# Layer-1 attention stage: head 0's row maxima split into four query chunks and interleaved with its score steps

A Trainium2 kernel in raw Bass, reviewed for correctness before it was run.

## The reference

~~~python
import numpy as np
import jax
import jax.numpy as jnp
def _softmax(x, axis=-1):
    return jax.nn.softmax(x, axis=axis)
def _gelu(x):
    return jax.nn.gelu(x, approximate=True)
def _silu(x):
    return jax.nn.silu(x)
def _sigmoid(x):
    return jax.nn.sigmoid(x)
def _layernorm(x, axis=-1, eps=1e-05):
    m = jnp.mean(x, axis=axis, keepdims=True)
    v = jnp.var(x, axis=axis, keepdims=True)
    return (x - m) / jnp.sqrt(v + eps)
def _scatter_add(tgt, idx, src, axis=0):
    return tgt.at[idx].add(src)
def _segment_sum(src, seg, n):
    return jax.ops.segment_sum(src, seg, n)
kernel_name = 'mk_prb_d2_jaxref_r8_bea230'
def setup_inputs(seed: int=0):
    np.random.seed(seed)
    _w = jnp.asarray
    def _L0_attn_setup():
        import jax, jax.numpy as jnp
        import numpy as np
        ALPHA = 1.2
        A = 1.0
        BANDWIDTH = 1.0
        D_INTRINSIC = 2
        SPHERE_RADIUS = 1.0
        NUM_HEADS = 16
        HIDDEN = 128
        HEAD_DIM = HIDDEN // NUM_HEADS
        EPS = 1e-07
        def _l2norm(t):
            n = jnp.sqrt(jnp.sum(t * t, axis=-1, keepdims=True))
            return t / jnp.maximum(n, 1e-12)
        key = jax.random.key(seed)
        k1, k2, k3, k4, k5 = jax.random.split(key, 5)
        B, S = (2, 256)
        scale = 0.02
        return {'x': jax.random.normal(k1, (B, S, HIDDEN), dtype=jnp.float32), 'w_qkv': jax.random.normal(k2, (3 * HIDDEN, HIDDEN), dtype=jnp.float32) * scale, 'b_qkv': jnp.zeros((3 * HIDDEN,), dtype=jnp.float32), 'w_out': jax.random.normal(k3, (HIDDEN, HIDDEN), dtype=jnp.float32) * scale, 'b_out': jnp.zeros((HIDDEN,), dtype=jnp.float32)}
    _L0_attn_in = _L0_attn_setup()
    def _L0_ffn_setup():
        import jax, jax.numpy as jnp
        import numpy as np
        DIM = 128
        HIDDEN = 384
        SCALE = 1.0 / 127.0
        def _dequant(w_int, dtype):
            return w_int.astype(dtype) * jnp.asarray(SCALE, dtype)
        key = jax.random.key(seed)
        k_x, k_g, k_u, k_d = jax.random.split(key, 4)
        x = jax.random.normal(k_x, (4, 256, DIM), dtype=jnp.float32)
        w_gate = jax.random.randint(k_g, (HIDDEN, DIM), -127, 128, dtype=jnp.int32)
        w_up = jax.random.randint(k_u, (HIDDEN, DIM), -127, 128, dtype=jnp.int32)
        w_down = jax.random.randint(k_d, (DIM, HIDDEN), -127, 128, dtype=jnp.int32)
        return {'x': x, 'w_gate': w_gate, 'w_up': w_up, 'w_down': w_down}
    _L0_ffn_in = _L0_ffn_setup()
    def _L1_attn_setup():
        import jax, jax.numpy as jnp
        import numpy as np
        B, N, D = (4, 256, 128)
        H, HD = (16, 64)
        MAX_SEQ = 512
        INNER = H * HD
        def _rope_tables(n, head_dim):
            inv_freq = 1.0 / 10000.0 ** (jnp.arange(0, head_dim, 2, dtype=jnp.float32) / head_dim)
            pos = jnp.arange(n, dtype=jnp.float32)
            ang = pos[:, None] * inv_freq[None, :]
            return (jnp.sin(ang), jnp.cos(ang))
        key = jax.random.key(seed)
        ks = jax.random.split(key, 5)
        s = 0.02
        return {'x': jax.random.normal(ks[0], (B, N, D), dtype=jnp.float32), 'ln_gamma': jnp.ones((D,), jnp.float32), 'ln_beta': jnp.zeros((D,), jnp.float32), 'w_qkv': jax.random.normal(ks[1], (D, 3 * INNER), dtype=jnp.float32) * s, 'w_out': jax.random.normal(ks[2], (INNER, D), dtype=jnp.float32) * s, 'b_out': jnp.zeros((D,), jnp.float32)}
    _L1_attn_in = _L1_attn_setup()
    def _L1_ffn_setup():
        import jax, jax.numpy as jnp
        import numpy as np
        D_IN, D_HID = (128, 512)
        def _ternary(key, shape):
            return jax.random.randint(key, shape, -1, 2).astype(jnp.float32)
        def _tlin(x, w, s):
            return jnp.einsum('bsi,oi->bso', x, w) * s
        key = jax.random.key(seed)
        ks = jax.random.split(key, 12)
        inv = lambda fan: 1.0 / np.sqrt(fan).astype(np.float32)
        return {'x': jax.random.normal(ks[0], (4, 256, D_IN), dtype=jnp.float32), 'w1_w': _ternary(ks[1], (D_HID, D_IN)), 'w1_s': jax.random.uniform(ks[2], (D_HID,), dtype=jnp.float32) * inv(D_IN), 'w2_w': _ternary(ks[3], (D_HID, D_IN)), 'w2_s': jax.random.uniform(ks[4], (D_HID,), dtype=jnp.float32) * inv(D_IN), 'h1_w': _ternary(ks[5], (D_HID, D_HID)), 'h1_s': jax.random.uniform(ks[6], (D_HID,), dtype=jnp.float32) * inv(D_HID), 'h2_w': _ternary(ks[7], (D_HID, D_HID)), 'h2_s': jax.random.uniform(ks[8], (D_HID,), dtype=jnp.float32) * inv(D_HID), 'w3_w': _ternary(ks[9], (D_IN, D_HID)), 'w3_s': jax.random.uniform(ks[10], (D_IN,), dtype=jnp.float32) * inv(D_HID)}
    _L1_ffn_in = _L1_ffn_setup()
    _d = {'L0_attn_x': _L0_attn_in['x'], 'L0_attn_w_qkv': _L0_attn_in['w_qkv'], 'L0_attn_b_qkv': _L0_attn_in['b_qkv'], 'L0_attn_w_out': _L0_attn_in['w_out'], 'L0_attn_b_out': _L0_attn_in['b_out'], 'L0_ffn_w_gate': _L0_ffn_in['w_gate'], 'L0_ffn_w_up': _L0_ffn_in['w_up'], 'L0_ffn_w_down': _L0_ffn_in['w_down'], 'L1_attn_ln_gamma': _L1_attn_in['ln_gamma'], 'L1_attn_ln_beta': _L1_attn_in['ln_beta'], 'L1_attn_w_qkv': _L1_attn_in['w_qkv'], 'L1_attn_w_out': _L1_attn_in['w_out'], 'L1_attn_b_out': _L1_attn_in['b_out'], 'L1_ffn_w1_w': _L1_ffn_in['w1_w'], 'L1_ffn_w1_s': _L1_ffn_in['w1_s'], 'L1_ffn_w2_w': _L1_ffn_in['w2_w'], 'L1_ffn_w2_s': _L1_ffn_in['w2_s'], 'L1_ffn_h1_w': _L1_ffn_in['h1_w'], 'L1_ffn_h1_s': _L1_ffn_in['h1_s'], 'L1_ffn_h2_w': _L1_ffn_in['h2_w'], 'L1_ffn_h2_s': _L1_ffn_in['h2_s'], 'L1_ffn_w3_w': _L1_ffn_in['w3_w'], 'L1_ffn_w3_s': _L1_ffn_in['w3_s']}
    _x0 = _d['L0_attn_x']
    _d['L0_attn_x'] = jax.random.normal(jax.random.fold_in(jax.random.key(seed), 1), (1, 2048, 128), dtype=_x0.dtype)
    del _x0
    return _d
def reference(L0_attn_x, L0_attn_w_qkv, L0_attn_b_qkv, L0_attn_w_out, L0_attn_b_out, L0_ffn_w_gate, L0_ffn_w_up, L0_ffn_w_down, L1_attn_ln_gamma, L1_attn_ln_beta, L1_attn_w_qkv, L1_attn_w_out, L1_attn_b_out, L1_ffn_w1_w, L1_ffn_w1_s, L1_ffn_w2_w, L1_ffn_w2_s, L1_ffn_h1_w, L1_ffn_h1_s, L1_ffn_h2_w, L1_ffn_h2_s, L1_ffn_w3_w, L1_ffn_w3_s):
    def _L0_attn_ref(x, w_qkv, b_qkv, w_out, b_out):
        import jax, jax.numpy as jnp
        import numpy as np
        ALPHA = 1.2
        A = 1.0
        BANDWIDTH = 1.0
        D_INTRINSIC = 2
        SPHERE_RADIUS = 1.0
        NUM_HEADS = 16
        HIDDEN = 128
        HEAD_DIM = HIDDEN // NUM_HEADS
        EPS = 1e-07
        def _l2norm(t):
            n = jnp.sqrt(jnp.sum(t * t, axis=-1, keepdims=True))
            return t / jnp.maximum(n, 1e-12)
        B, S, H = x.shape
        qkv = x @ w_qkv.T + b_qkv
        q, k, v = jnp.split(qkv, 3, axis=-1)
        to_heads = lambda t: t.reshape(B, S, NUM_HEADS, HEAD_DIM).transpose(0, 2, 1, 3)
        q = _l2norm(to_heads(q))
        k = _l2norm(to_heads(k))
        v = to_heads(v)
        cos = jnp.einsum('bhsd,bhtd->bhst', q, k)
        g_dist = jnp.arccos(jnp.clip(cos, -1.0 + EPS, 1.0 - EPS)) * SPHERE_RADIUS
        attn_score = (1.0 + g_dist / BANDWIDTH ** 0.5) ** (-D_INTRINSIC - ALPHA)
        n_r = jnp.sum(attn_score, axis=-1)
        n_c = jnp.sum(attn_score, axis=-2)
        k_tilde = (n_r ** (-A))[..., :, None] * attn_score * (n_c ** (-A))[..., None, :]
        probs = k_tilde / jnp.maximum(jnp.sum(k_tilde, axis=-1, keepdims=True), 1e-12)
        out = jnp.einsum('bhst,bhtd->bhsd', probs, v)
        out = out.transpose(0, 2, 1, 3).reshape(B, S, H)
        return out @ w_out.T + b_out
    def _L0_ffn_ref(x, w_gate, w_up, w_down):
        import jax, jax.numpy as jnp
        import numpy as np
        DIM = 128
        HIDDEN = 384
        SCALE = 1.0 / 127.0
        def _dequant(w_int, dtype):
            return w_int.astype(dtype) * jnp.asarray(SCALE, dtype)
        wg = _dequant(w_gate, x.dtype)
        wu = _dequant(w_up, x.dtype)
        wd = _dequant(w_down, x.dtype)
        gate = jnp.einsum('bsd,hd->bsh', x, wg)
        up = jnp.einsum('bsd,hd->bsh', x, wu)
        h = jax.nn.silu(gate) * up
        return jnp.einsum('bsh,dh->bsd', h, wd)
    def _L1_attn_ref(x, ln_gamma, ln_beta, w_qkv, w_out, b_out):
        import jax, jax.numpy as jnp
        import numpy as np
        B, N, D = (4, 256, 128)
        H, HD = (16, 64)
        MAX_SEQ = 512
        INNER = H * HD
        def _rope_tables(n, head_dim):
            inv_freq = 1.0 / 10000.0 ** (jnp.arange(0, head_dim, 2, dtype=jnp.float32) / head_dim)
            pos = jnp.arange(n, dtype=jnp.float32)
            ang = pos[:, None] * inv_freq[None, :]
            return (jnp.sin(ang), jnp.cos(ang))
        b, n, d = x.shape
        mu = jnp.mean(x, axis=-1, keepdims=True)
        var = jnp.var(x, axis=-1, keepdims=True)
        xn = (x - mu) / jnp.sqrt(var + 1e-05) * ln_gamma + ln_beta
        qkv = xn @ w_qkv
        q, k, v = jnp.split(qkv, 3, axis=-1)
        def to_heads(t):
            return t.reshape(b, n, H, HD).transpose(0, 2, 1, 3)
        q, k, v = (to_heads(q), to_heads(k), to_heads(v))
        sin, cos = _rope_tables(n, HD)
        sin = sin[None, None]
        cos = cos[None, None]
        half = HD // 2
        def rotate(t):
            t1, t2 = (t[..., :half], t[..., half:])
            return jnp.concatenate([t1 * cos - t2 * sin, t2 * cos + t1 * sin], axis=-1)
        qr, kr = (rotate(q), rotate(k))
        scale = HD ** (-0.5)
        scores = jnp.einsum('bhid,bhjd->bhij', qr, kr) * scale
        probs = jax.nn.softmax(scores, axis=-1)
        out = jnp.einsum('bhij,bhjd->bhid', probs, v)
        out = out.transpose(0, 2, 1, 3).reshape(b, n, INNER)
        return out @ w_out + b_out
    def _L1_ffn_ref(x, w1_w, w1_s, w2_w, w2_s, h1_w, h1_s, h2_w, h2_s, w3_w, w3_s):
        import jax, jax.numpy as jnp
        import numpy as np
        D_IN, D_HID = (128, 512)
        def _ternary(key, shape):
            return jax.random.randint(key, shape, -1, 2).astype(jnp.float32)
        def _tlin(x, w, s):
            return jnp.einsum('bsi,oi->bso', x, w) * s
        h = jax.nn.silu(_tlin(x, w1_w, w1_s)) * _tlin(x, w2_w, w2_s)
        h = jax.nn.gelu(_tlin(h, h1_w, h1_s), approximate=False)
        h = jax.nn.gelu(_tlin(h, h2_w, h2_s), approximate=False)
        return _tlin(h, w3_w, w3_s)
    x = L0_attn_x
    xn = _layernorm(x, axis=-1)
    x = x + _L0_attn_ref(xn, L0_attn_w_qkv, L0_attn_b_qkv, L0_attn_w_out, L0_attn_b_out) + _L0_ffn_ref(xn, L0_ffn_w_gate, L0_ffn_w_up, L0_ffn_w_down)
    xn = _layernorm(x, axis=-1)
    x = x + _L1_attn_ref(xn, L1_attn_ln_gamma, L1_attn_ln_beta, L1_attn_w_qkv, L1_attn_w_out, L1_attn_b_out) + _L1_ffn_ref(xn, L1_ffn_w1_w, L1_ffn_w1_s, L1_ffn_w2_w, L1_ffn_w2_s, L1_ffn_h1_w, L1_ffn_h1_s, L1_ffn_h2_w, L1_ffn_h2_s, L1_ffn_w3_w, L1_ffn_w3_s)
    return x
_drawn_inputs = setup_inputs
def setup_inputs(seed=0):
    import zlib
    import numpy as np
    out = dict(_drawn_inputs(seed))
    spreads = {'L0_attn_b_qkv': (0.0, 0.1),
     'L0_attn_b_out': (0.0, 0.1),
     'L1_attn_ln_gamma': (1.0, 0.2),
     'L1_attn_ln_beta': (0.0, 0.1),
     'L1_attn_b_out': (0.0, 0.1)}
    factors = {}
    for name, (base, spread) in spreads.items():
        noise = np.random.default_rng([zlib.crc32(name.encode()), seed]).standard_normal(out[name].shape)
        drawn = base * np.exp(spread * noise) if base else spread * noise
        out[name] = jnp.asarray(drawn.astype(out[name].dtype))
    for name, factor in factors.items():
        out[name] = (out[name] * factor).astype(out[name].dtype)
    return out
~~~

## The kernel before

This version passed the check below.

Parts that the change does not touch are left out, as marked.

~~~python
from contextlib import ExitStack
import math
import concourse.bass as bass
from concourse import mybir
ALU = mybir.AluOpType
ACT = mybir.ActivationFunctionType
AX = mybir.AxisListType
F32 = mybir.dt.float32
BF16 = mybir.dt.bfloat16
F16 = mybir.dt.float16
I32 = mybir.dt.int32
P = 128
S = 2048
D = 128
NT = S // P
BANK = 512
NCH = S // BANK
H = 16
HD0 = D // H
F0 = 384
M0 = F0 // P
DEQ = 1.0 / 127.0
NPART = 3
KST = NPART * NPART * HD0
NRM = 4
GEXP = -3.2
HALF_PI = math.pi / 2
NL = 5
GQK = 16.0
G4 = GQK ** 4
NMON = HD0 * (HD0 + 1) // 2
KM = 3 * NMON + 3
F_ROWS = (1.0, -100.125 / 256.0, 521.5 / 256.0)
K_POLY = (-2.1846223063749584, 3.418558850654099, 5.138217388621812, 36.4915944782492, 0.04828310725080549)
VC = 32
HD1 = 64
INNER = H * HD1
F1 = 512
M1 = F1 // P
QS = 16.0
MROW = 2048.0
SM = 1.0 / (math.sqrt(HD1) * QS * QS)
SC = BANK
NS = S // SC
TS = SC // P
VW = 2 * HD1 + 2
VN = 2 * HD1 + 1
OW = BANK // 2
NPR = 8
NHL = 8
def stage_project0(nc, io, sb):
    v0, base, ident, ident_b, qkn = sb["v0"], sb["base"], sb["ident"], sb["ident_b"], sb["qkn"]
    with ExitStack() as ctx:
        def t(name, shape, dt=F32):
            return ctx.enter_context(nc.sbuf_tensor(name, shape, dt))
        def sem(name):
            return ctx.enter_context(nc.semaphore(name))
# ... lines 58 to 81 left out
        psT = ctx.enter_context(nc.psum_tensor("psT0", [P, 2, BANK], F32))
        psQ = ctx.enter_context(nc.psum_tensor("psQ0", [P, 2, BANK], F32))
        psG = ctx.enter_context(nc.psum_tensor("psG0", [P, 2, BANK], F32))
        psU = ctx.enter_context(nc.psum_tensor("psU0", [P, 2, BANK], F32))
# ... lines 86 to 101 left out
        with nc.Block() as block:
            @block.sync
            def _(sp):
                sp.dma_start(x_in[:, :, :], io["x"].rearrange("a (n p) d -> p (a n) d", p=P)).then_inc(x_loaded, 16)
                sp.dma_start(ident[:, :], io["ident"]).then_inc(wq_loaded, 16)
                sp.dma_start(w_qkv[:, :], io["w_qkv0_t"]).then_inc(wq_loaded, 16)
                sp.dma_start(b_qkv[:, :], io["b_qkv0"].partition_broadcast(P)).then_inc(wq_loaded, 16)
# ... lines 109 to 120 left out
            def _(eng):
# ... lines 122 to 132 left out
                link(last)
                eng.tensor_scalar(var[:, :], mv[:, :, 1], 1e-5, None, ALU.add).then_inc(var_ready, 1)
                eng.wait_ge(sd_ready, 1)
                link(eng.reciprocal(tmp[:, :], sd[:, :]))
# ... lines 137 to 156 left out
                groups = qkn[:, :, :].rearrange("p n (g d) -> p (n g) d", d=HD0)
                eng.tensor_reduce(n2[:, :], groups, AX.X, ALU.add).then_inc(n2_ready, 1)
                eng.wait_ge(nrm_ready, 1)
                link(eng.tensor_scalar(nrm[:, :], nrm[:, :], 1e-30, None, ALU.max))
# ... lines 161 to 298 left out
def stage_attention0(nc, io, sb):
    v0, attn0, ident, fac = sb["v0"], sb["attn0"], sb["ident"], sb["fac"]
    two = sb["base"][:, :, :].rearrange("p n d -> p (n d)")
    S_MIN = math.sqrt(1.0 - (1.0 - 2.0 ** -23) ** 2)
    G_MAX = 1.0 / (1.0 + S_MIN)
    B1, K1, K2, K3, KA = K_POLY
    NQ = NT - NL
    RA = 4
    GROUPS = (0, NL, NL + 4, NL + 7, NT - 2, NT - 1, NT)
    NG = len(GROUPS) - 1
    NM0 = 2 * NT
    NCU = 2 * NQ
    PAIRS = tuple(range(0, NL, 2)) + (NL,)
    NSG = len(PAIRS) - 1
    RAISE, FOLD, CLOSE = range(3)
# ... lines 314 to 322 left out
    NRING = R1 + 2 * len(wide)
    RS = NRING - 4
# ... lines 325 to 343 left out
    ROOT_US, CHUNK_US, PRODUCT_US, LOAD_US, LAG_US = 0.954, 0.625, 4.35, 1.3, 2.0
# ... lines 345 to 359 left out
    with ExitStack() as ctx:
        def t(name, shape, dt=F32):
            return ctx.enter_context(nc.sbuf_tensor(name, shape, dt))
        def sem(name):
            return ctx.enter_context(nc.semaphore(name))
# ... lines 365 to 375 left out
        m_ps = ctx.enter_context(nc.psum_tensor("m_ps", [P, 2, 2 * BANK], F32))
        r_ps = ctx.enter_context(nc.psum_tensor("r_ps", [P, 2, BANK], F32))
        o_ps = ctx.enter_context(nc.psum_tensor("o_ps", [P, BANK], F32))
        t_ps = ctx.enter_context(nc.psum_tensor("t_ps", [P, 4, P], F32))
# ... lines 380 to 401 left out
        with nc.Block() as block:
            @block.sync
            def _(sp):
                def load(h):
                    for i in range(NPART):
                        for j in range(NPART):
                            row = HD0 * (NPART * j + i)
                            sp.dma_start(qst[row:row + HD0, :], io["parts"][i, 0, h, :, :]).then_inc(stacks_loaded, 16)
                            sp.dma_start(kst[row:row + HD0, :], io["parts"][j, 1, h, :, :]).then_inc(stacks_loaded, 16)
                load(0)
                with sp.Fori(1, H) as h:
# ... lines 413 to 447 left out
            def _(eng):
# ... lines 449 to 451 left out
                eng.memset(vh[:, :, HD0 + 1:HD0 + 2], 1.0)
                eng.tensor_copy(ident_h[:, :], ident[:, :]).then_inc(const_ready, 1)
                def stack(h, x):
                    eng.wait_ge(fac_turned, 2 * h + x + 1)
                    eng.tensor_scalar(mst[:, x, :], st_ps[x][0:KM, :], -1.0 if x else 1.0, None, ALU.mult)\
                       .then_inc(mst_ready, 1)
                def raised(h, j):
                    at = u_at(j)
                    w = width(at)
                    for i in range(S // w):
# ... lines 462 to 465 left out
                        eng.scalar_tensor_tensor(out=u, in0=u, scalar=-B1 * S_MIN * G4, in1=slot(at + i),
                                                 op0=ALU.max, op1=ALU.subtract).then_inc(ring_read, 1)
                def folded(h, j):
                    at = v_at(j)
# ... lines 470 to 510 left out
                def finish_rows(h):
# ... lines 512 to 519 left out
                    eng.wait_ge(rows_done, h * 5 + 2)
                    eng.tensor_scalar(quad[:, :, :, 1:2], total, 1e-12, None, ALU.max).then_inc(rows_done, 1)
                    eng.wait_ge(rows_done, h * 5 + 3)
                    eng.reciprocal(left, quad[:, :, :, 1:2]).then_inc(rows_done, 1)
# ... lines 524 to 530 left out
                    last.then_inc(attn_ready, 1)
                def head(h, first=False, last=False):
                    for j in range(RA):
                        raised(h, j)
# ... lines 535 to 571 left out
            def _(eng):
# ... lines 573 to 584 left out
                def theta(h, g):
# ... lines 586 to 591 left out
                    eng.activation(wt[:, k:k + many, :], wt[:, k:k + many, :], ACT.Ln, bias=theta_bias[:, 0:1],
                                   scale=-2.0 if k >= NQ else -KA / (G4 * G4 * G4 * GQK * GQK)).then_inc(ln_done, 1)
                def score(h, p):
                    k = tile_of(p)
# ... lines 596 to 624 left out
            def _(eng):
# ... lines 626 to 644 left out
                def ring(h, r, last=False):
# ... lines 646 to 656 left out
                    else:
                        free = R1 if r == R1 + 2 else r - 2 if r <= RS + 1 else r - 4 if r < RS + 3 else RS + 1
                        eng.wait_ge(ring_read, NRING * h + (RS if r == RS else free))
                    if RS < r < RS + 3 and not last:
                        eng.wait_ge(mst_ready, 2 * (h + 1) + r - RS)
# ... lines 662 to 672 left out
                def weigh(h, p):
                    k = tile_of(p)
                    eng.wait_ge(vh_ready, NT * (h + 1) + p + 1)
                    if p == 0 and not (isinstance(h, int) and h == 0):
                        eng.wait_ge(o_copied, h)
                    for c in range(NCH):
# ... lines 679 to 681 left out
                def turn(h):
                    eng.wait_ge(o_copied, h + 1)
                    for j in range(4):
                        mm = eng.transpose(t_ps[:, j, :], o_sb[:, cols(j)], ident[:, :])
                    mm.then_inc(o_turned, 1)
                def start(h):
# ... lines 688 to 690 left out
                    ring(h, 1)
                def head(h, first=False, last=False):
                    done = 2
                    for g in range(NM0):
                        if g >= 2:
                            square(h, g)
                        if g == 8 and not first:
                            weigh(h - 1, NT - 1)
                        for r in range(done, ring_to[g]):
                            ring(h, r)
                        done = max(done, ring_to[g])
                    for r in range(done, RS):
                        ring(h, r)
                        if r == s_at(2) and not first:
                            turn(h - 1)
                    if not last:
                        for x in range(2):
                            turn_factors(h + 1, x)
# ... lines 709 to 716 left out
                    for p in range(GROUPS[1], GROUPS[3]):
                        weigh(h, p)
                    if not last:
                        start(h + 1)
                    for p in range(GROUPS[3], NT - 1):
# ... lines 722 to 727 left out
                start(0)
                head(0, first=True)
                with eng.Fori(1, H - 1) as h:
                    head(h)
                head(H - 1, last=True)
                weigh(H - 1, NT - 1)
                turn(H - 1)
def norm_on_vector(eng, link, src, dst, stats, mv, var, sd, tmp, var_ready, sd_ready, n):
# ... lines 736 to 740 left out
    link(last)
    eng.tensor_scalar(var[:, :], mv[:, :, 1], 1e-5, None, ALU.add).then_inc(var_ready, 1)
    eng.wait_ge(sd_ready, n)
    link(eng.reciprocal(tmp[:, :], sd[:, :]))
    link(eng.tensor_tensor(tmp[:, :], tmp[:, :], var[:, :], ALU.mult))
    link(eng.tensor_tensor(tmp[:, :], tmp[:, :], sd[:, :], ALU.add))
    link(eng.reciprocal(tmp[:, :], tmp[:, :]))
    link(eng.tensor_scalar(tmp[:, :], tmp[:, :], 2.0, None, ALU.mult))
    for k in range(NT):
        last = eng.tensor_scalar(dst[:, k, :], src[:, k, :], mv[:, k, 0:1], tmp[:, k:k + 1],
                                 ALU.subtract, ALU.mult)
    link(last)
def stage_project1(nc, io, sb):
    base, attn0, ident, xn2T, xn = sb["base"], sb["attn0"], sb["ident"], sb["xn2T"], sb["xn2"]
    HB = 8
    HALF = HD1 // 2
    with ExitStack() as ctx:
        def t(name, shape, dt=F32):
            return ctx.enter_context(nc.sbuf_tensor(name, shape, dt))
        def sem(name):
            return ctx.enter_context(nc.semaphore(name))
# ... lines 762 to 770 left out
        ra, rb = t("ra", [P, 2, BANK]), t("rb", [P, 2, BANK])
        hl = t("hl", [P, 2, 2 * H, 2, HD1], F16)
        v_st = t("v_st", [P, 2, H, 4, VW], F16)
        stg = t("stg1", [P, 2, 2 * H, BANK], F16)
        psA = ctx.enter_context(nc.psum_tensor("psA1", [P, 2, BANK], F32))
        psR = ctx.enter_context(nc.psum_tensor("psR1", [P, 4, BANK], F32))
        psB = ctx.enter_context(nc.psum_tensor("psB1", [P, 2, 2 * BANK], F16))
# ... lines 778 to 790 left out
        last_stored = sem("last_stored")
        with nc.Block() as block:
            @block.sync
            def _(sp):
# ... lines 795 to 798 left out
                for k in range(NT):
                    if k % 4 == 3 and k < NT - 1:
                        n_ = k // 4
                        sp.wait_ge(v_low, 2 * k + 2)
# ... lines 803 to 823 left out
            def _(eng):
# ... lines 825 to 829 left out
                eng.wait_ge(weights_loaded, 16 * 6)
                eng.tensor_copy(ident_h[:, :], ident[:, :])
                eng.memset(v_st[:, :, :, :, HD1:HD1 + 1], QS)
                eng.memset(v_st[:, :, :, :, VN:VW], 0.0)
                link(eng.tensor_tensor(base[:, :, :], base[:, :, :],
# ... lines 835 to 871 left out
                for k in range(NT):
# ... lines 873 to 879 left out
                    for b in range(2):
                        eng.wait_ge(v_high, 2 * k + b + 1)
                        vv = v_st[:, k // 4 % 2, b * HB:(b + 1) * HB, k % 4, :]
                        eng.scalar_tensor_tensor(out=vv[:, :, HD1 + 1:VN],
                                                 in0=psA[:, b, :].rearrange("p (h e) -> p h e", h=HB), scalar=QS,
                                                 in1=vv[:, :, 0:HD1], op0=ALU.mult, op1=ALU.subtract)\
                           .then_inc(v_low, 1)
            @block.scalar
            def _(eng):
# ... lines 889 to 906 left out
                def high_v(k, b):
                    eng.wait_ge(qkv_ps, 6 * k + 5 + b)
                    if k == 8 or k == 12:
                        eng.wait_ge(v_stored[k // 4 % 2], 16)
                    eng.activation(v_st[:, k // 4 % 2, b * HB:(b + 1) * HB, k % 4, 0:HD1],
                                   psA[:, b, :].rearrange("p (h e) -> p h e", h=HB), ACT.Copy, scale=QS)\
                       .then_inc(v_high, 1)
                def stage(k, g):
                    eng.wait_ge(hl_ps, 4 * k + g + 1)
                    if k % 4 == 0 and k >= 8:
                        eng.wait_ge(qk_stored[k // 4 % 2], 32 * (k // 8))
                    eng.activation(stg[:, k // 4 % 2, g * HB:(g + 1) * HB, k % 4 * P:(k % 4 + 1) * P],
# ... lines 919 to 942 left out
            def _(eng):
                def turn(src, i):
                    for g in range(NCH):
                        if 4 * i + g >= 2:
                            eng.wait_ge(taken, 4 * i + g - 1)
                        for j in range(4):
                            mm = eng.transpose(psA[:, g % 2, j * P:(j + 1) * P], src[:, 4 * g + j, :], ident[:, :])
                        mm.then_inc(turned, 1)
                eng.wait_ge(weights_loaded, 16 * 6)
# ... lines 952 to 963 left out
                def qkv(k, b):
                    if k >= 1:
                        if b < 4:
                            eng.wait_ge(rope_read, 4 * (k - 1) + b + 1)
                        else:
                            eng.wait_ge(v_low, 2 * (k - 1) + b - 3)
                    dst = psR[:, b, :] if b < 4 else psA[:, b - 4, :]
                    eng.matmul(dst, xaT[:, k * P:(k + 1) * P], w_qkv[:, b * BANK:(b + 1) * BANK],
                               start=True, stop=True).then_inc(qkv_ps, 1)
# ... lines 973 to 988 left out
                        if more:
                            qkv(k + 1, b)
                        if b >= 1:
                            turn_halves(k, b - 1)
                    if more:
                        qkv(k + 1, 4)
                        qkv(k + 1, 5)
                    turn_halves(k, 3)
def stage_attention1(nc, io, sb):
    attn1, ident = sb["attn1"], sb["ident"]
    KP = NT // 2
    STEPS = NS * KP
    NMX = NT * NCH
    MX0, MX1 = 2, STEPS - 5
    mx_at = [min(NMX, max(0, -(-NMX * (i - MX0) // (MX1 - MX0)))) for i in range(STEPS + 1)]
    LOW, SUM = 2, 4
    LV = 4
    with ExitStack() as ctx:
        def t(name, shape, dt=F32):
            return ctx.enter_context(nc.sbuf_tensor(name, shape, dt))
        def sem(name):
            return ctx.enter_context(nc.semaphore(name))
        qa, qb = t("qa", [P, 2, S], F16), t("qb", [P, 2, S], F16)
        ka, kb = t("ka", [P, 2, S], F16), t("kb", [P, 2, S], F16)
        vh = t("vh1", [P, 2, NT, VW], F16)
        pr = t("pr", [P, NPR, 2, SC])
        hi, lo = t("hi", [P, NHL, 2, SC], F16), t("lo", [P, NHL, 2, SC], F16)
        mx4, mx = t("mx4", [P, NT, NCH]), t("mx", [P, NT])
        mrow = t("mrow", [NT, P], F16)
        sums, rden = t("sums", [P, TS, VN]), t("rden", [P, TS])
        s_ps = ctx.enter_context(nc.psum_tensor("s_ps", [P, 2, 2, SC], F32))
        pv_ps = ctx.enter_context(nc.psum_tensor("pv_ps", [P, 2, BANK], F32))
        mx_ps = ctx.enter_context(nc.psum_tensor("mx_ps", [P, 2, BANK], F32))
        const_ready, loaded, mrow_loaded = sem("const_ready"), sem("loaded_d"), sem("mrow_loaded")
        mx_done, mx_taken, mx_ready = sem("mx_done"), sem("mx_taken"), sem("mx_ready")
        mt_ps, mt_copied = sem("mt_ps"), sem("mt_copied")
        s_done, exp_done, hi_done = sem("s_done"), sem("exp_done"), sem("hi_done")
        lo_vector, lo_gpsimd = sem("lo_vector"), sem("lo_gpsimd")
        pv_done = sem("pv_done1")
        sums_taken, div_ready, attn_ready = sem("sums_taken"), sem("div_ready"), sem("attn_ready1")
        rest_loaded, v_loaded = sem("rest_loaded"), sem("v_loaded")
        def head(g, par):
            return 2 * g + par
        def on_vector(i):
            return i % LV == LV - 1
        def wait_low(eng, h, i):
            if on_vector(i):
                eng.wait_ge(lo_vector, STEPS // LV * (h + 1) + i // LV + 1)
            else:
                eng.wait_ge(lo_gpsimd, STEPS // LV * (LV - 1) * (h + 1) + i // LV * (LV - 1) + i % LV + 1)
        def low(eng, h, i, lo_done):
            eng.wait_ge(hi_done, STEPS * h + i + 1)
            eng.wait_ge(pv_done, STEPS * (h + 2) + i + 1 - NHL)
            eng.tensor_tensor(lo[:, i % NHL, :, :], pr_slot(i), hi[:, i % NHL, :, :],
                              ALU.subtract).then_inc(lo_done, 1)
        def pr_slot(i):
            return pr[:, i % NPR, :, :]
        with nc.Block() as block:
            @block.sync
            def _(sp):
                def load(g, par):
                    h = head(g, par)
                    sp.wait_ge(s_done, STEPS * (h + 1))
                    q, k = io["qk1"][0], io["qk1"][1]
                    for dst, src, sem_ in ((qa[:, par, :], q[h, :, :], loaded),
                                           (ka[0:HD1, par, :], k[h, 0:HD1, :], loaded),
                                           (ka[HD1:P, par, :], k[h, 0:HD1, :], loaded),
                                           (qb[0:HD1, par, :], q[h, 0:HD1, :], rest_loaded),
                                           (kb[0:HD1, par, :], k[h, HD1:P, :], rest_loaded)):
                        sp.dma_start(dst, src).then_inc(sem_, 16)
                    sp.wait_ge(pv_done, STEPS * (h + 1))
                    sp.dma_start(vh[:, par, :, :].rearrange("p n e -> p (n e)"),
                                 io["v1"][h, :, :, :].rearrange("p n e -> p (n e)")).then_inc(v_loaded, 16)
                def maxima(g, par):
                    sp.wait_ge(mt_copied, head(g, par) + 2)
                    sp.dma_start(qb[HD1:HD1 + 1, par, :].rearrange("a (n t) -> a n t", t=P),
                                 mrow[:, :]).then_inc(mrow_loaded, 16)
                with sp.Fori(0, H // 2) as g:
                    for par in range(2):
                        load(g, par)
                        maxima(g, par)
                for dst, src in ((sb["w1"][:, :], io["w1_t"]), (sb["w2"][:, :], io["w2_t"]),
                                 (sb["sc"][:, 0, :], io["w1_s"]), (sb["sc"][:, 1, :], io["w2_s"]),
                                 (sb["sc"][:, 2, :], io["h1_s"]), (sb["sc"][:, 3, :], io["h2_s"]),
                                 (sb["h1"][:, :, :], io["h1_t"].rearrange("(k p) o -> p k o", p=P))):
                    sp.dma_start(dst, src).then_inc(sb["weights2_loaded"], 16)
            @block.vector
            def _(eng):
                for par in range(2):
                    last = eng.memset(kb[HD1:HD1 + 1, par, :], MROW)
                last.then_inc(const_ready, 1)
                def reduce_bank(h, q):
                    eng.wait_ge(mx_done, NMX * h + q + 1)
                    eng.tensor_reduce(mx4[:, q // NCH, q % NCH:q % NCH + 1], mx_ps[:, q % 2, :], AX.X, ALU.max)\
                       .then_inc(mx_taken, 1)
                def maxima(h):
                    eng.wait_ge(mx_taken, NMX * (h + 1) + 2)
                    eng.tensor_reduce(mx[:, :], mx4[:, :, :], AX.X, ALU.max).then_inc(mx_ready, 1)
                def row(h):
                    eng.wait_ge(mt_ps, h + 1)
                    eng.wait_ge(mrow_loaded, 16 * h + 16)
                    eng.tensor_scalar(mrow[:, :], mx_ps[0:NT, 0, 0:P], -1.0 / MROW, None, ALU.mult)\
                       .then_inc(mt_copied, 1)
                def take(h, c):
                    n_ = NS * h + c
                    eng.wait_ge(sums_taken, n_ + 2)
                    eng.reciprocal(rden[:, :].unsqueeze(2), sums[:, :, HD1:HD1 + 1])
                    eng.tensor_tensor(sums[:, :, 0:HD1], sums[:, :, 0:HD1], sums[:, :, HD1 + 1:VN], ALU.add)\
                       .then_inc(div_ready, 1)
                    eng.wait_ge(div_ready, n_ + 1)
                    eng.tensor_tensor(attn1[:, c * TS:(c + 1) * TS, bass.ds(h * HD1, HD1)], sums[:, :, 0:HD1],
                                      rden[:, :].unsqueeze(2).to_broadcast([P, TS, HD1]), ALU.mult)\
                       .then_inc(attn_ready, 1)
                def one(g, par, first=False, last=False):
                    h = head(g, par)
                    for i in range(STEPS):
                        if not last:
                            for q in range(mx_at[i], mx_at[i + 1]):
                                reduce_bank(h + 1, q)
                            if i == MX1:
                                maxima(h + 1)
                            if i == MX1 + 2:
                                row(h + 1)
                        if i % KP == SUM and not (first and i == SUM):
                            take(h - 1 if i == SUM else h, (i // KP - 1) % NS)
                        if (i >= LOW or not first) and on_vector(i - LOW):
                            low(eng, h, i - LOW, lo_vector)
                    if last:
                        for i in range(STEPS - LOW, STEPS):
                            if on_vector(i):
                                low(eng, h, i, lo_vector)
                        take(h, NS - 1)
                for q in range(NMX):
                    reduce_bank(0, q)
                maxima(0)
                row(0)
                one(0, 0, first=True)
                one(0, 1)
                with eng.Fori(1, H // 2 - 1) as g:
                    one(g, 0)
                    one(g, 1)
                one(H // 2 - 1, 0)
                one(H // 2 - 1, 1, last=True)
            @block.gpsimd
            def _(eng):
                with eng.Fori(0, H) as h:
                    for i in range(STEPS):
                        if not on_vector(i):
                            low(eng, h, i, lo_gpsimd)
            @block.scalar
            def _(eng):
                eng.preload_act_table(ACT.Exp)
                def high(h, i):
                    eng.wait_ge(exp_done, STEPS * h + i + 3)
                    eng.wait_ge(pv_done, STEPS * (h + 2) + i + 1 - NHL)
                    eng.activation(hi[:, i % NHL, :, :], pr_slot(i), ACT.Copy).then_inc(hi_done, 1)
                def take(h, c):
                    eng.wait_ge(attn_ready, NS * h + c + 1)
                    eng.wait_ge(pv_done, STEPS * (h + 2) + (c + 1) * KP)
                    eng.activation(sums[:, :, :].rearrange("p (b j) e -> p b j e", b=2),
                                   pv_ps[:, :, :].rearrange("p b (j e) -> p b j e", e=OW)[:, :, :, 0:VN],
                                   ACT.Copy).then_inc(sums_taken, 1)
                def one(h, first=False, last=False):
                    for i in range(STEPS):
                        eng.wait_ge(s_done, STEPS * (h + 2) + i + 1)
                        wait_low(eng, h, i - NPR)
                        eng.activation(pr_slot(i), s_ps[:, i % 2, :, :], ACT.Exp, scale=SM).then_inc(exp_done, 1)
                        if i % KP == SUM and not (first and i == SUM):
                            take(h - 1 if i == SUM else h, (i // KP - 1) % NS)
                        if i >= 1 or not first:
                            high(h, i - 1)
                    if last:
                        high(h, STEPS - 1)
                        take(h, NS - 1)
                one(0, first=True)
                with eng.Fori(1, H - 1) as h:
                    one(h)
                one(H - 1, last=True)
            @block.tensor
            def _(eng):
                def mx_bank(h, par, q):
                    if q == 0:
                        eng.wait_ge(loaded, 16 * 3 * (h + 1))
                        eng.wait_ge(mt_copied, h + 1)
                    eng.wait_ge(mx_taken, NMX * h + q + 1)
                    j, c = q // NCH, q % NCH
                    eng.matmul(mx_ps[:, q % 2, :], qa[:, par, j * P:(j + 1) * P],
                               ka[:, par, c * BANK:(c + 1) * BANK], start=True, stop=True).then_inc(mx_done, 1)
                def mx_turn(h):
                    eng.wait_ge(rest_loaded, 16 * 2 * (h + 1))
                    eng.wait_ge(mx_ready, h + 1)
                    eng.transpose(mx_ps[0:NT, 0, 0:P], mx[:, :], ident[:, :]).then_inc(mt_ps, 1)
                def scores(h, par, i):
                    if i == 0:
                        eng.wait_ge(mrow_loaded, 16 * (h + 2))
                    eng.wait_ge(exp_done, STEPS * h + i + 1)
                    c, kp = i // KP, i % KP
                    w = slice(c * SC, (c + 1) * SC)
                    for n_ in range(2):
                        k = 2 * kp + n_
                        eng.matmul(s_ps[:, i % 2, n_, :], ka[:, par, k * P:(k + 1) * P], qa[:, par, w],
                                   start=True, stop=False)
                        mm = eng.matmul(s_ps[:, i % 2, n_, :], kb[0:HD1 + 1, par, k * P:(k + 1) * P],
                                        qb[0:HD1 + 1, par, w], start=False, stop=True)
                    mm.then_inc(s_done, 1)
                def weigh(h, par, i):
                    c, kp = i // KP % NS, i % KP
                    if i == 0:
                        eng.wait_ge(v_loaded, 16 * (h + 1))
                    if kp == 0:
                        eng.wait_ge(sums_taken, NS * h + c + 1)
                    wait_low(eng, h, i)
                    for n_ in range(2):
                        k = 2 * kp + n_
                        for j in range(TS):
                            for half, cols in ((hi, VN), (lo, HD1 + 1)):
                                mm = eng.matmul(pv_ps[:, j // 2, j % 2 * OW:j % 2 * OW + cols],
                                                half[:, i % NHL, n_, j * P:(j + 1) * P], vh[:, par, k, 0:cols],
                                                start=(k == 0 and j % 2 == 0 and half is hi),
                                                stop=(k == NT - 1 and half is lo), skip_group_check=True)
                    mm.then_inc(pv_done, 1)
                def one(g, par, first=False, last=False):
                    h = head(g, par)
                    for i in range(STEPS):
                        q0, q1 = (mx_at[i], mx_at[i + 1]) if not last else (0, 0)
                        for q in range(q0, min(q0 + 1, q1)):
                            mx_bank(h + 1, 1 - par, q)
                        if i + 1 < STEPS:
                            scores(h, par, i + 1)
                        elif not last:
                            scores(h + 1, 1 - par, 0)
                        for q in range(q0 + 1, q1):
                            mx_bank(h + 1, 1 - par, q)
                        if i == MX1 + 1 and not last:
                            mx_turn(h + 1)
                        if i >= SUM or not first:
                            weigh(h, par if i >= SUM else 1 - par, i - SUM)
                    if last:
                        for i in range(STEPS - SUM, STEPS):
                            weigh(h, par, i)
                eng.sem_inc(pv_done, 2 * STEPS)
                eng.sem_inc(lo_vector, STEPS // LV)
                eng.sem_inc(lo_gpsimd, STEPS - STEPS // LV)
                eng.sem_inc(s_done, 2 * STEPS)
                eng.sem_inc(mx_taken, 2)
                eng.sem_inc(mt_copied, 1)
                eng.sem_inc(exp_done, 2)
                eng.sem_inc(sums_taken, 1)
                eng.sem_inc(attn_ready, 1)
                eng.sem_inc(mrow_loaded, 16)
                eng.wait_ge(const_ready, 1)
                for q in range(NMX):
                    mx_bank(0, 0, q)
                mx_turn(0)
                scores(0, 0, 0)
                one(0, 0, first=True)
                one(0, 1)
                with eng.Fori(1, H // 2 - 1) as g:
                    one(g, 0)
                    one(g, 1)
                one(H // 2 - 1, 0)
                one(H // 2 - 1, 1, last=True)
def stage_output(nc, io, sb):
    base, attn1, xn2T, ident = sb["base"], sb["attn1"], sb["xn2T"], sb["ident"]
    MO = INNER // P
    with ExitStack() as ctx:
        def t(name, shape, dt=F32):
            return ctx.enter_context(nc.sbuf_tensor(name, shape, dt))
        def sem(name):
            return ctx.enter_context(nc.semaphore(name))
# ... lines 1259 to 1265 left out
        psG = ctx.enter_context(nc.psum_tensor("psG1", [P, 2, BANK], F32))
        psU = ctx.enter_context(nc.psum_tensor("psU1", [P, 2, BANK], F32))
        psH = ctx.enter_context(nc.psum_tensor("psH1", [P, 2, BANK], F32))
        psO = ctx.enter_context(nc.psum_tensor("psO1", [P, 2, BANK], F32))
# ... lines 1270 to 1277 left out
        NM = NCH * M1
        with nc.Block() as block:
            @block.sync
            def _(sp):
# ... lines 1282 to 1292 left out
            def _(eng):
# ... lines 1294 to 1317 left out
                def turn(k):
                    for b in range(2):
                        if k >= 1:
                            eng.wait_ge(aT_ready, 2 * (k - 1) + b + 1)
                        for j in range(4):
                            mm = eng.transpose(psU[:, b, j * P:(j + 1) * P],
                                               attn1[:, k, (4 * b + j) * P:(4 * b + j + 1) * P], ident[:, :])
                        mm.then_inc(turned, 1)
                turn(0)
# ... lines 1327 to 1382 left out
def program(nc, io):
    with ExitStack() as ctx:
        def keep(stack, name, shape, dt=F32):
            return stack.enter_context(nc.sbuf_tensor(name, shape, dt))
        sb = dict(ident=keep(ctx, "ident", [P, P]), base=keep(ctx, "base", [P, NT, D]))
        two = keep(ctx, "two", [P, 2, S])
        sb |= dict(xn2T=two[:, 0, :], xn2=two[:, 1, :].rearrange("p (n d) -> p n d", n=NT),
                   qkn=two[:, :, :].rearrange("p a (n d) -> p (a n) d", n=NT // 2))
        with ExitStack() as layer0:
            sb |= dict(ident_b=keep(layer0, "ident_b", [P, P], BF16), v0=keep(layer0, "v0", [P, NT, D]),
# ... lines 1393 to 1395 left out
                       weights1_loaded=layer0.enter_context(nc.semaphore("weights1_loaded")))
            sb["attn0"] = sb["v0"]
            with ExitStack() as pairs:
                sb |= dict(mono_x=keep(pairs, "mono_x", [P, 2, NT, HD0]), mono_p=keep(pairs, "mono_p", [P, 2, NT, NMON]),
                           fac=keep(pairs, "fac", [P, 2, NT, KM], F16),
                           mono=pairs.enter_context(nc.semaphore("mono")),
                           mono_ready=pairs.enter_context(nc.semaphore("mono_ready")),
                           base_stored=pairs.enter_context(nc.semaphore("base_stored")))
# ... lines 1404 to 1406 left out
        with ExitStack() as layer1:
            sb |= dict(attn1=keep(layer1, "attn1", [P, NT, INNER]), w1=keep(layer1, "w1", [P, F1]),
                       w2=keep(layer1, "w2", [P, F1]), sc=keep(layer1, "sc", [P, 4, M1]),
                       h1=keep(layer1, "h1", [P, M1, F1]),
                       weights2_loaded=layer1.enter_context(nc.semaphore("weights2_loaded")))
            stage_attention1(nc, io, sb)
            stage_output(nc, io, sb)
def kernel(**inputs):
    import numpy as _np
    import concourse.bacc as _bacc
    from concourse.bass_utils import run_bass_kernel_spmd as _run
    a = {k: _np.asarray(v) for k, v in inputs.items()}
    half = HD1 // 2
    freq = (_np.float32(1.0) / _np.float32(10000.0) ** (_np.arange(0, HD1, 2, dtype=_np.float32)
                                                        / _np.float32(HD1))).astype(_np.float32)
    ang = _np.arange(S, dtype=_np.float32)[:, None] * freq[None, :]
    cos_t = (QS * _np.cos(ang)).astype(_np.float32)
    sin_t = (QS * _np.sin(ang)).astype(_np.float32)
    ins = {
        "x": a["L0_attn_x"],
        "ident": _np.eye(P, dtype=_np.float32),
        "cos_t": cos_t,
        "sin_t": _np.stack([-sin_t, sin_t], axis=1),
# ... lines 1430 to 1449 left out
    for name, v in ins.items():
        v = _np.ascontiguousarray(v)
        arrays[f"in_{name}"] = v
        io[name] = nc.dram_tensor(f"in_{name}", v.shape, mybir.dt.from_np(v.dtype), kind="ExternalInput").ap()
    io["parts"] = nc.dram_tensor("parts_dram", (NPART, 2, H, HD0, S), BF16).ap()
    io["base"] = nc.dram_tensor("base_dram", (P, NT * D), F32).ap()
    io["qk1"] = nc.dram_tensor("qk1", (2, H, P, S), F16).ap()
    io["v1"] = nc.dram_tensor("v1", (H, P, NT, VW), F16).ap()
    io["out"] = nc.dram_tensor("out", (1, S, D), F32, kind="ExternalOutput").ap()
# ... lines 1459 to 1462 left out
~~~

## The change

Before the change, all 64 bank products and reductions for head 0's row maxima ran before its first score step, with nothing to hide them. The new version computes only the first 512-query chunk up front (16 banks). It then spreads the other 48 banks of head 0 and all 64 of head 1 over the first 27 steps of the first pass. Each chunk gets its own reduction, transpose, scaled row and DMA into `qb`, and the semaphore thresholds of later heads move up by the three extra rounds.

~~~diff
--- before.py
+++ after.py
@@ -1000,8 +1000,13 @@
     STEPS = NS * KP
     NMX = NT * NCH
     MX0, MX1 = 2, STEPS - 5
     mx_at = [min(NMX, max(0, -(-NMX * (i - MX0) // (MX1 - MX0)))) for i in range(STEPS + 1)]
+    NQ1 = NMX // NS
+    FIRST = [4] * (NS * 4 - 4) + [5] * 4 + [4] * 11
+    first_at = [NQ1 + sum(FIRST[:i]) for i in range(STEPS + 1)]
+    TURN0 = [4 * c for c in range(1, NS)]
+    assert first_at[MX1] == 2 * NMX and all(first_at[4 * c] == NQ1 * (c + 1) for c in range(NS))
     LOW, SUM = 2, 4
     LV = 4
     with ExitStack() as ctx:
         def t(name, shape, dt=F32):
@@ -1059,12 +1064,22 @@
                     sp.wait_ge(pv_done, STEPS * (h + 1))
                     sp.dma_start(vh[:, par, :, :].rearrange("p n e -> p (n e)"),
                                  io["v1"][h, :, :, :].rearrange("p n e -> p (n e)")).then_inc(v_loaded, 16)
                 def maxima(g, par):
-                    sp.wait_ge(mt_copied, head(g, par) + 2)
+                    sp.wait_ge(mt_copied, head(g, par) + NS + 1)
                     sp.dma_start(qb[HD1:HD1 + 1, par, :].rearrange("a (n t) -> a n t", t=P),
                                  mrow[:, :]).then_inc(mrow_loaded, 16)
-                with sp.Fori(0, H // 2) as g:
+                def first_maxima(c):
+                    sp.wait_ge(mt_copied, c + 2)
+                    sp.dma_start(qb[HD1:HD1 + 1, 0, c * SC:(c + 1) * SC].rearrange("a (n t) -> a n t", t=P),
+                                 mrow[0:TS, :]).then_inc(mrow_loaded, 16)
+                load(0, 0)
+                first_maxima(0)
+                load(0, 1)
+                for c in range(1, NS):
+                    first_maxima(c)
+                maxima(0, 1)
+                with sp.Fori(1, H // 2) as g:
                     for par in range(2):
                         load(g, par)
                         maxima(g, par)
                 for dst, src in ((sb["w1"][:, :], io["w1_t"]), (sb["w2"][:, :], io["w2_t"]),
@@ -1084,11 +1099,20 @@
                 def maxima(h):
                     eng.wait_ge(mx_taken, NMX * (h + 1) + 2)
                     eng.tensor_reduce(mx[:, :], mx4[:, :, :], AX.X, ALU.max).then_inc(mx_ready, 1)
                 def row(h):
-                    eng.wait_ge(mt_ps, h + 1)
-                    eng.wait_ge(mrow_loaded, 16 * h + 16)
+                    eng.wait_ge(mt_ps, h + NS)
+                    eng.wait_ge(mrow_loaded, 16 * (h + NS))
                     eng.tensor_scalar(mrow[:, :], mx_ps[0:NT, 0, 0:P], -1.0 / MROW, None, ALU.mult)\
+                       .then_inc(mt_copied, 1)
+                def first_maxima(c):
+                    eng.wait_ge(mx_taken, NQ1 * (c + 1) + 2)
+                    eng.tensor_reduce(mx[:, c * TS:(c + 1) * TS], mx4[:, c * TS:(c + 1) * TS, :], AX.X, ALU.max)\
+                       .then_inc(mx_ready, 1)
+                def first_row(c):
+                    eng.wait_ge(mt_ps, c + 1)
+                    eng.wait_ge(mrow_loaded, 16 * c + 16)
+                    eng.tensor_scalar(mrow[0:TS, :], mx_ps[0:TS, 0, 0:P], -1.0 / MROW, None, ALU.mult)\
                        .then_inc(mt_copied, 1)
                 def take(h, c):
                     n_ = NS * h + c
                     eng.wait_ge(sums_taken, n_ + 2)
@@ -1101,10 +1125,17 @@
                        .then_inc(attn_ready, 1)
                 def one(g, par, first=False, last=False):
                     h = head(g, par)
                     for i in range(STEPS):
+                        if first:
+                            if i in TURN0:
+                                first_row(i // 4)
+                            for q in range(first_at[i], first_at[i + 1]):
+                                reduce_bank(q // NMX, q % NMX)
+                            if i + 1 in TURN0:
+                                first_maxima((i + 1) // 4)
                         if not last:
-                            for q in range(mx_at[i], mx_at[i + 1]):
+                            for q in range(mx_at[i], mx_at[i + 1]) if not first else ():
                                 reduce_bank(h + 1, q)
                             if i == MX1:
                                 maxima(h + 1)
                             if i == MX1 + 2:
@@ -1117,12 +1148,12 @@
                         for i in range(STEPS - LOW, STEPS):
                             if on_vector(i):
                                 low(eng, h, i, lo_vector)
                         take(h, NS - 1)
-                for q in range(NMX):
+                for q in range(NQ1):
                     reduce_bank(0, q)
-                maxima(0)
-                row(0)
+                first_maxima(0)
+                first_row(0)
                 one(0, 0, first=True)
                 one(0, 1)
                 with eng.Fori(1, H // 2 - 1) as g:
                     one(g, 0)
@@ -1168,20 +1199,32 @@
             def _(eng):
                 def mx_bank(h, par, q):
                     if q == 0:
                         eng.wait_ge(loaded, 16 * 3 * (h + 1))
-                        eng.wait_ge(mt_copied, h + 1)
+                    if isinstance(h, int) and h == 0:
+                        if q % NQ1 == 0:
+                            eng.wait_ge(mt_copied, q // NQ1 + 1)
+                    elif q == 0:
+                        eng.wait_ge(mt_copied, h + NS)
                     eng.wait_ge(mx_taken, NMX * h + q + 1)
                     j, c = q // NCH, q % NCH
                     eng.matmul(mx_ps[:, q % 2, :], qa[:, par, j * P:(j + 1) * P],
                                ka[:, par, c * BANK:(c + 1) * BANK], start=True, stop=True).then_inc(mx_done, 1)
                 def mx_turn(h):
                     eng.wait_ge(rest_loaded, 16 * 2 * (h + 1))
-                    eng.wait_ge(mx_ready, h + 1)
+                    eng.wait_ge(mx_ready, h + NS)
                     eng.transpose(mx_ps[0:NT, 0, 0:P], mx[:, :], ident[:, :]).then_inc(mt_ps, 1)
+                def first_turn(c):
+                    if c == 0:
+                        eng.wait_ge(rest_loaded, 16 * 2)
+                    eng.wait_ge(mx_ready, c + 1)
+                    eng.transpose(mx_ps[0:TS, 0, 0:P], mx[:, c * TS:(c + 1) * TS], ident[:, :]).then_inc(mt_ps, 1)
                 def scores(h, par, i):
-                    if i == 0:
-                        eng.wait_ge(mrow_loaded, 16 * (h + 2))
+                    if isinstance(h, int) and h == 0:
+                        if i % KP == 0:
+                            eng.wait_ge(mrow_loaded, 16 * (i // KP + 2))
+                    elif i == 0:
+                        eng.wait_ge(mrow_loaded, 16 * (h + NS + 1))
                     eng.wait_ge(exp_done, STEPS * h + i + 1)
                     c, kp = i // KP, i % KP
                     w = slice(c * SC, (c + 1) * SC)
                     for n_ in range(2):
@@ -1209,21 +1252,34 @@
                     mm.then_inc(pv_done, 1)
                 def one(g, par, first=False, last=False):
                     h = head(g, par)
                     for i in range(STEPS):
-                        q0, q1 = (mx_at[i], mx_at[i + 1]) if not last else (0, 0)
+                        q0, q1 = (mx_at[i], mx_at[i + 1]) if not (first or last) else (0, 0)
+                        turns = first and i in TURN0
+                        fresh = [divmod(q, NMX) for q in range(first_at[i], first_at[i + 1])] if first else []
+                        cut = 0 if turns else 2
+                        for hq, q in fresh[:cut]:
+                            mx_bank(hq, hq, q)
                         for q in range(q0, min(q0 + 1, q1)):
                             mx_bank(h + 1, 1 - par, q)
                         if i + 1 < STEPS:
                             scores(h, par, i + 1)
                         elif not last:
                             scores(h + 1, 1 - par, 0)
                         for q in range(q0 + 1, q1):
                             mx_bank(h + 1, 1 - par, q)
+                        if turns:
+                            first_turn(i // 4)
+                        else:
+                            for hq, q in fresh[cut:]:
+                                mx_bank(hq, hq, q)
                         if i == MX1 + 1 and not last:
                             mx_turn(h + 1)
                         if i >= SUM or not first:
                             weigh(h, par if i >= SUM else 1 - par, i - SUM)
+                        if turns:
+                            for hq, q in fresh:
+                                mx_bank(hq, hq, q)
                     if last:
                         for i in range(STEPS - SUM, STEPS):
                             weigh(h, par, i)
                 eng.sem_inc(pv_done, 2 * STEPS)
@@ -1236,11 +1292,11 @@
                 eng.sem_inc(sums_taken, 1)
                 eng.sem_inc(attn_ready, 1)
                 eng.sem_inc(mrow_loaded, 16)
                 eng.wait_ge(const_ready, 1)
-                for q in range(NMX):
+                for q in range(NQ1):
                     mx_bank(0, 0, q)
-                mx_turn(0)
+                first_turn(0)
                 scores(0, 0, 0)
                 one(0, 0, first=True)
                 one(0, 1)
                 with eng.Fori(1, H // 2 - 1) as g:
~~~

## The check

The check is the build for the chip, then a run in the instruction-level simulator with its race detector on. The run must end, and the outputs must be finite and agree with the reference within bounds. The ways it can end:

A. it passes
B. a data race: two accesses to the same memory (SBUF, PSUM or DRAM) that nothing orders, a PSUM bank conflict among them
C. a semaphore race: a wait that different increments can meet, or an increment or clear that is not ordered with a wait and can change what the wait sees
D. deadlock or hang: instructions wait on each other for ever, whether the build finds the cycle, the simulator stops, or the run times out
E. NaN or inf turns up in an output or on the way
F. wrong values: finite, but they differ from the reference by more than the check allows
G. a read of memory that was never written or still holds another tile's data, or an access out of bounds
H. the build refuses the kernel: no space, an operand or instruction that the hardware rules do not allow, or a check of the builder such as low-precision accumulation
I. the chip stops the program with an error

## The review, before the run

Constants: NS=4, KP=8, STEPS=32, NMX=64, NQ1=16, MX1=27. `FIRST` has 12+4+11=27 entries summing to 112, so `first_at[27]`=128, and `first_at` at 0, 4, 8, 12 is 16, 32, 48, 64. The assert holds.

**Semaphore counts**
- `mt_copied`: 1 initial, 4 from head 0, then one per head. `maxima` on sync waits `head(g, par) + NS + 1`, which is 6 for head 1 and 20 for head 15 (1+4+15). `mx_bank` of head 1 waits 5, after `first_row(3)`; head 2 waits 6, after `row(1)`.
- `mrow_loaded`: 16 initial, 64 from head 0. `row(1)` waits 80. `scores(1, 1, 0)` waits 96. Head 0 waits 32, 48, 64 and 80 at steps 0, 8, 16 and 24. Head 15 waits 320 = 16+64+240.
- `mx_ready` and `mt_ps`: four for head 0, then one per head; `h + NS` matches both.
- `mx_done` and `mx_taken` remain 64 per head, in the same global order on TensorE and VectorE.

**`mx_ps`**
- A bank is rewritten only after `mx_taken >= NMX*h+q+1`, so bank q-2 has been reduced.
- `first_turn(c)` overwrites bank 0 after `mx_ready >= c+1`. `first_maxima(c)` raises that only after all 16(c+1) reductions.
- The next write to bank 0 is q=16, 32 or 48, or head 1's q=0. It waits `mt_copied` of 2, 3, 4 or 5, so `first_row` has read the transpose. Bank 1 follows in TensorE order. No collision.

**`mx4`, `mx`, `mrow`**
- Head 1 starts rewriting `mx4` at vector step 12, after `first_row(3)` has waited for `mt_ps` 4, which follows `mx_ready` 4.
- `mrow[0:TS]` is rewritten only after the previous DMA's full 16. Only one such DMA is in flight, so a 4-row DMA using fewer queues cannot fill another's count.
- `first_maxima(3)` may land before TensorE reaches its wait for 64 at step 15. It is issued only after VectorE has seen 64, so that wait is not ambiguous.

**`qb`**
- Chunk c goes to columns 512c to 512c+511 of partition 64. Transposed row j comes from `mx[:, 4c+j]`, so the layout is right.
- Scores of chunk c-1 read other columns. Head 2's overwrite of parity 0 is behind `s_done >= 96`.

**Loads**
- `load(0, 1)` now runs after `first_maxima(0)`. `mt_copied >= 2` implies TensorE has passed its head-0 waits on `loaded` (48) and `rest_loaded` (32), so head 1's increments cannot satisfy them.
- Its `s_done` and `pv_done` waits need 64, which the initial increments supply, so sync cannot block ahead of `first_maxima(1)`.
- The two V loads share `v_loaded`, and TensorE's wait for 16 comes only at step 4. The old order had the same structure. The first V load also has 16 reductions, about 10 µs, to land first.

**Deadlock, first pass**
- Step 4: TensorE issues `scores(5)` (needs exp 3), then `first_turn(1)` (needs vector step 3, fed by banks up to 31 from TensorE step 3), then `weigh(0)`, then banks 32 to 35.
- VectorE waits in the mirrored order: `first_row(1)`, then those reductions.
- Vector `low(3)` at step 5 precedes its consumer `weigh(3)` at TensorE step 7.
- Step 12: `weigh(8)` needs ScalarE's `take(0, 0)`, which needs `weigh(7)` from step 11 and scores 12. VectorE's `take` follows banks 64 to 68, and ScalarE does not need it until step 20.
- `scores(8)` at step 7 needs `first_row(1)` from vector step 4 and its DMA.
- Banks end at step 26, `maxima(1)` is at 27, `mx_turn(1)` at 28, `row(1)` at 29, and `scores(1, 1, 0)` at 31. No cycle.

**Loop trips and numerics**
- For register-valued `h`, `isinstance(h, int)` is false and the `elif` branch applies. Non-first passes have empty `fresh`, so their order is unchanged.
- Sixteen banks cover four query tiles over all four key chunks, so the maxima have the same values as before.
- The [4,128] transpose and [1,4,128] DMA destination are smaller forms of shapes already in use.

The place that deserves the least trust is the turn step at i=12, where head 0's last transpose, head 1's first banks and both `take` calls meet. It closes as traced.

A 90%, B 3%, C 2%, D 2%, E 0.5%, F 1%, G 0.5%, H 1%, I 0%

Forecast: A

## The result

The version failed with a semaphore race.

~~~text
SemaphoreRace: PE (I-11019) waits for semaphore $196 v_loaded >= 16, which can be met by SP (I-8253) (incremented it to 16) and also by SP (I-8263) (incremented it to 32): on hardware the wait may pass after either.
~~~

## The repair

A later version passed the same check. Against the failing version:

~~~diff
--- before.py
+++ after.py
@@ -1068,18 +1068,19 @@
                     sp.wait_ge(mt_copied, head(g, par) + NS + 1)
                     sp.dma_start(qb[HD1:HD1 + 1, par, :].rearrange("a (n t) -> a n t", t=P),
                                  mrow[:, :]).then_inc(mrow_loaded, 16)
                 def first_maxima(c):
                     sp.wait_ge(mt_copied, c + 2)
                     sp.dma_start(qb[HD1:HD1 + 1, 0, c * SC:(c + 1) * SC].rearrange("a (n t) -> a n t", t=P),
                                  mrow[0:TS, :]).then_inc(mrow_loaded, 16)
                 load(0, 0)
                 first_maxima(0)
+                sp.wait_ge(v_loaded, 16)
                 load(0, 1)
                 for c in range(1, NS):
                     first_maxima(c)
                 maxima(0, 1)
                 with sp.Fori(1, H // 2) as g:
                     for par in range(2):
                         load(g, par)
                         maxima(g, par)
                 for dst, src in ((sb["w1"][:, :], io["w1_t"]), (sb["w2"][:, :], io["w2_t"]),
~~~

## Why

**The fault.** Two transfers on the sync queue raise `v_loaded`, and the changed start of the sync block lets both be outstanding before TensorE's first wait on it:

- `load(0, 0)` ends with the transfer into `vh[:, 0, ...]`, which takes `v_loaded` to 16.
- `first_maxima(0)` waits `mt_copied` for 2 and sends the row.
- `load(0, 1)` ends with the transfer into `vh[:, 1, ...]`, which takes `v_loaded` to 32.

The numbers in the message fit. From I-8253 the code has one wait and one transfer in `first_maxima(0)`, then the `s_done` wait, five transfers, the `pv_done` wait and the V transfer. That is ten statements, which leads to I-8263.

The waiter is `eng.wait_ge(v_loaded, 16 * (h + 1))` in `weigh` at `i == 0`. For head 0 the threshold is 16. The call comes at step 4 of the first pass, because `weigh` runs `SUM` = 4 steps late.

Nothing holds the second transfer back until the first has landed:

- Its waits on `s_done` and `pv_done` ask for 32 * 2 = 64, and the initial `sem_inc` of `2 * STEPS` supplies that.
- `mt_copied >= 2` follows `first_row(0)`, `mt_ps` and `first_turn(0)`. That path proves TensorE's waits on `loaded` for 48 and `rest_loaded` for 32, and says nothing about `v_loaded`.

So a wait for 16 can pass on increments from either transfer.

**What the change did to it.** Sync did not hold the second V transfer behind the first in the version that passed either, where `maxima(0, 0)` stood between the two loads, but there TensorE reached its wait for 16 only after it had waited for head 1's `loaded`, whose transfers are queued behind the first V transfer. Two distances changed:

- Sync issued the second load after 64 bank reductions. It now issues it after 16.
- On TensorE the wait used to come after eight banks of head 1, the first of them held by head 1's `loaded`. It now comes after 16 more banks of head 0, each held by `mx_taken`, and after `first_turn(1)`.

The second V transfer can land before TensorE reaches its wait. That TensorE no longer waits for head 1's `loaded` before this wait likely explains why the check speaks now, but no run shown gives the detector's exact rule.

**The repair.** The single added line `sp.wait_ge(v_loaded, 16)` stands between `first_maxima(0)` and `load(0, 1)`. The second V transfer cannot be issued until the first has landed in full. TensorE's wait for 16 may still come when the count is 32, but passing it then always means that `vh[:, 0, ...]` is complete. This cures the pair and does not merely hide it. Nothing else differs.

The new wait is not open to the same doubt, since only the first V transfer has been issued when sync meets it. It cannot block the queue for ever, because that transfer is already on its way.

**What is not settled.** The repair orders only this pair. From head 2 on, the V load waits `pv_done` for `STEPS * (h + 1)`, which proves that head h-2 is fully weighed. TensorE's wait for head h-1 is not covered. For example, the `pv_done` wait for 96 does not prove that TensorE has passed its wait for 32. The repaired version passed with those pairs as they are. The two V transfers of such a pair are issued about one pass apart, though the later one is issued only about a step before TensorE's wait for the earlier. Whether the detector accepts them by timing or by rule is not shown. One semaphore per `par` half would be the more general form (not run).

## On a chip

It could do harm: the Trainium skill's page "DMA: Bandwidth & Descriptors" says that when two transfers in flight share one semaphore, early completions of the second can fill the count before the first has fully landed, and reports stale partitions from this on trn2. Here TensorE could then weigh head 0 with unfinished bytes of `vh[:, 0, ...]` and give wrong values. Whether the first V transfer would really still be in flight by step 4 is not shown by any run.

## The review in hindsight

The review reached the right semaphore and let it go: "The two V loads share `v_loaded`, and TensorE's wait for 16 comes only at step 4. The old order had the same structure. The first V load also has 16 reductions, about 10 µs, to land first." Precedent and elapsed time stood in there for an ordering. Neither closes the suspicion. That the old version passed does not show that the pair is ordered in the new one, where TensorE no longer waits for head 1's `loaded` before its wait for 16.

Two bullets earlier it applied the right test to `loaded` and `rest_loaded`: "`mt_copied >= 2` implies TensorE has passed its head-0 waits". The same question for `v_loaded` fails on the code alone. The wait sits in `weigh` at step 4, `mt_copied >= 2` is reached before step 0, and no line on sync waits on `v_loaded`. The review had also worked out that the `s_done` and `pv_done` waits of 64 are met by the initial increments. It used that only to rule out a deadlock, when it also meant that neither of those waits held the second V load back until the first had landed. C received 2%.

The counts for `mt_copied`, `mrow_loaded` and `mx_taken` drew no complaint in the failing run, and the repaired version passed with them unchanged.

## What to carry to other kernels

When a change moves a prefetch earlier, or a consumer's wait later, list every semaphore the prefetch raises. For each one on which the consumer's wait counts the earlier transfer but not the later, find the line that proves, before the later transfer is issued, either that the earlier transfer has landed or that its consumer has passed its wait, or else the wait by which the consumer already knows, when it meets its own, that the earlier transfer has landed. A threshold met by initial increments proves none of these. Neither microseconds of slack nor the fact that an earlier version passed with the same pair counts as an ordering. Here a wait on the first transfer's full count, before the second was issued, ordered the pair.
